# A change to a kernel

A Trainium2 kernel in Tile for eight cores. Each change is traced through the code before it is run; then its result is given, and at the end why.

## The inputs

From the reference program:

~~~python
kernel_name = 'mk_xattn_seq_d1_seqx_r4_2e50fa'
_drawn_inputs = setup_float32
def setup_float32(seed: int=0):
    np.random.seed(seed)
    _w = jnp.asarray
    def _rec_inputs():
        import jax
        import jax.numpy as jnp
        _rk = jax.random.key(0)
        x = -0.000125 + 0.9999 * jax.random.normal(jax.random.fold_in(_rk, 1), (8, 512, 512), jnp.float32)
        _lenS = 512 - jax.random.randint(jax.random.fold_in(_rk, 7), (8,), 0, max(1, 512 // 4) + 1, jnp.int32)
        _lenS2 = 1601 - jax.random.randint(jax.random.fold_in(_rk, 8), (8,), 0, max(1, 1601 // 4) + 1, jnp.int32)
        _ctx_1024P = jax.random.normal(jax.random.fold_in(_rk, 11), (8, 16, 256), jnp.float32)
        _ctx_1024c = jax.random.dirichlet(jax.random.fold_in(_rk, 511), 0.3 * jnp.ones((16,), jnp.float32), (8, 1601))
        _ctx_1024t = jnp.einsum('bsk,bkd->bsd', _ctx_1024c, _ctx_1024P)
        _ctx_1024t = _ctx_1024t * jax.lax.rsqrt(jnp.mean(jnp.square(_ctx_1024t)) + 1e-12) * 0.953939
        ctx_1024 = 4.13588e-05 + 0.999923 * (_ctx_1024t + 0.3 * jax.random.normal(jax.random.fold_in(_rk, 611), (8, 1601, 256), jnp.float32))
        return (x, ctx_1024)
    x, ctx_1024 = _rec_inputs()
    def _L0_xattn_setup():
        import jax, jax.numpy as jnp
        import numpy as np
        EPS = 1e-06
        def _rmsnorm(x, w):
            var = jnp.mean(jnp.square(x), axis=-1, keepdims=True)
            return x * jax.lax.rsqrt(var + EPS) * w
        key = jax.random.key(0)
        ks = jax.random.split(key, 6)
        B, N, M = (4, 1024, 512)
        d_model, memory_dim = (512, 256)
        hidden_states = jax.random.normal(ks[0], (B, N, d_model), dtype=jnp.float32)
        memory = jax.random.normal(ks[1], (B, M, memory_dim), dtype=jnp.float32)
        W_mem = jax.random.normal(ks[2], (d_model, memory_dim), dtype=jnp.float32) / np.sqrt(memory_dim)
        W_gate = jax.random.normal(ks[3], (d_model, 2 * d_model), dtype=jnp.float32) / np.sqrt(2 * d_model)
        b_gate = jax.random.normal(ks[4], (d_model,), dtype=jnp.float32) * 0.01
        norm_w = jnp.ones((d_model,), dtype=jnp.float32)
        return {'hidden_states': hidden_states, 'memory': memory, 'W_mem': W_mem, 'W_gate': W_gate, 'b_gate': b_gate, 'norm_w': norm_w}
    _L0_xattn_all = _L0_xattn_setup()
    _L0_xattn_in = {k: v for k, v in _L0_xattn_all.items() if k in ('W_mem', 'W_gate', 'b_gate', 'norm_w')}
    del _L0_xattn_all
    return {'x': x, 'ctx_1024': ctx_1024, 'L0_xattn_W_mem': _L0_xattn_in['W_mem'], 'L0_xattn_W_gate': _L0_xattn_in['W_gate'], 'L0_xattn_b_gate': _L0_xattn_in['b_gate'], 'L0_xattn_norm_w': _L0_xattn_in['norm_w']}
def setup_float32(seed=0):
    import zlib
    import numpy as np
    out = dict(_drawn_inputs(seed))
    spreads = {'L0_xattn_norm_w': (1.0, 0.2)}
    factors = {'L0_xattn_b_gate': 51.813}
    for name, (base, spread) in spreads.items():
        noise = np.random.default_rng([zlib.crc32(name.encode()), seed]).standard_normal(out[name].shape)
        drawn = base * np.exp(spread * noise) if base else spread * noise
        out[name] = jnp.asarray(drawn.astype(out[name].dtype))
    for name, factor in factors.items():
        out[name] = (out[name] * factor).astype(out[name].dtype)
    return out
def setup_inputs():
    return {k: jnp.asarray(v).astype(jnp.bfloat16) for k, v in setup_float32(0).items()}
~~~

## The kernel

This version passes the check below.

~~~python
import math
from concourse import bass, mybir
from concourse.libnrt import PhysicalAddress, get_dma_mask_from_physical
from concourse.masks import make_identity
from concourse.replica_groups import logical_to_physical_core_id
BF = mybir.dt.bfloat16
F32 = mybir.dt.float32
I32 = mybir.dt.int32
ACT = mybir.ActivationFunctionType
ALU = mybir.AluOpType
AX = mybir.AxisListType
ENG = mybir.EngineType
CORES = ("core_a", "core_b", "hbm")
N, D, M, E = 512, 512, 1601, 256
NJ, TAIL = 13, 65
SCALE = 1.0 / math.sqrt(D)
WARM = 17
LO_SAFE, HI_SAFE = 1e-20, 1e20
def input_shard_spec():
    return {
        "x": (CORES, None, None),
        "ctx_1024": (CORES, None, None),
        "L0_xattn_W_gate": (CORES, None),
    }
def kernel(tc, ins, outs):
    nc = tc.nc
    x, ctx = ins["x"], ins["ctx_1024"]
    w_mem, w_gate = ins["L0_xattn_W_mem"], ins["L0_xattn_W_gate"]
    b_gate, norm_w = ins["L0_xattn_b_gate"], ins["L0_xattn_norm_w"]
    out = outs[0]
    rows_of = lambda j: 128 if j < 12 else TAIL
    with (
        tc.sbuf_pool(name="sb", bufs=1) as sb,
        tc.sbuf_pool(name="wk", bufs=2) as wk,
        tc.psum_pool(name="ps", bufs=1) as ps,
    ):
        nbuf = {"w": 3, "g": 3, "mc": 2}
        def bank(tag, dt=F32):
            return ps.tile([128, 512 if dt is F32 else 1024], dt, name="bank_" + tag, tag=tag, bufs=nbuf[tag])
        ident = sb.tile([128, 128], BF, name="ident")
        xn = sb.tile([128, 4, 512], BF, name="xn")
        wm = sb.tile([128, 4, 256], BF, name="wm")
        cx = sb.tile([128, NJ, 256], BF, name="cx")
        wgs = sb.tile([64, 1024], BF, name="wgs")
        bb = sb.tile([128, 512], BF, name="bb")
        top = sb.tile([128, 128], BF, name="top")
        top1 = sb.tile([128, 128], BF, name="top1")
        nw = sb.tile([128, 512], BF, name="nw")
        ones = sb.tile([128, 128], BF, name="ones")
        xT = sb.tile([128, 4, 512], BF, name="xT")
        qT = sb.tile([128, 2, 512], BF, name="qT")
        cT = sb.tile([128, NJ, 2, 128], BF, name="cT")
        pT = sb.tile([128, NJ, 512], BF, name="pT")
        wms = sb.tile([64, 256], BF, name="wms")
        wg2T = sb.tile([128, 4, 64], BF, name="wg2T")
        mine = sb.tile([128, 8, 64], BF, name="mine")
        every = sb.tile([128, 8, 8, 64], BF, name="every")
        y = sb.tile([128, 4, 512], BF, name="y")
        land = sb.tile([128, 4, 8, 512], BF, name="land")
        xr = x[0].rearrange("(p j) d -> p j d", j=4)
        cbody = ctx[0, 0:1536, :].rearrange("(p j) e -> p j e", j=12)
        def load_c(eng, k):
            eng.dma_start(out=cx[:, 4 * k : 4 * k + 4, :], in_=cbody[:, 4 * k : 4 * k + 4, :])
        nc.sync.dma_start(out=xn[:, 0:2, 0:256], in_=xr[:, 0:2, 0:256])
        nc.scalar.dma_start(out=xn[:, 2:4, 0:256], in_=xr[:, 2:4, 0:256])
        nc.sync.dma_start(out=xn[:, :, 256:512], in_=xr[:, :, 256:512])
        nc.scalar.dma_start(out=wm[:], in_=w_mem[:, :].rearrange("(c p) e -> p c e", p=128))
        load_c(nc.sync, 0)
        nc.sync.dma_start(out=wgs[:], in_=w_gate[:, :])
        load_c(nc.sync, 1)
        load_c(nc.sync, 2)
        nc.sync.dma_start(out=cx[0:TAIL, 12, :], in_=ctx[0, 1536:1601, :])
        pid = nc.sync.partition_id()
        nc.sync.dma_start(out=wms[:], in_=w_mem[bass.ds(pid * 64, 64), :])
        def row(ap):
            return ap.rearrange("(o d) -> o d", o=1).broadcast_to([128, 512])
        nc.sync.dma_start(out=bb[:], in_=row(b_gate[:]))
        nc.sync.dma_start(out=nw[:], in_=row(norm_w[:]))
        nc.scalar.preload_act_table_set("exp_and_others")
        cc_cm = tc.collective(
            replica_groups=[list(range(8))], shared_outs=[every[:], land[:]], sems=17
        )
        with cc_cm as cc, tc.manual_schedule(engines={ENG.PE, ENG.DVE, ENG.Activation, ENG.SP}):
            nc.vector.memset(ones[:], 1.0)
            nc.vector.memset(top[:], 0.0)
            for i in range(3):
                nc.vector.memset(top[32 * i : 32 * i + 1, :], 1.0)
            nc.vector.memset(top1[:], 0.0)
            nc.vector.memset(top1[0:1, :], 1.0)
            make_identity(nc, ident[:])
            mhalf = sb.tile([128, 1], F32, name="mhalf")
            nc.gpsimd.memset(mhalf[:], -0.5)
            def tr(dst, src, n=128):
                nc.tensor.transpose(dst, src, ident[0:n, 0:n])
            def flat(ap):
                return ap.rearrange("p a b -> p (a b)")
            pd = bank("w")
            for i in range(WARM):
                nc.tensor.matmul(pd[:, 0:128], ones[:], ones[:], start=True, stop=True)
            def x_T(h):
                cs = (2 * h, 2 * h + 1)
                px = [bank("w", BF), bank("g", BF)]
                for js in ((0, 1), (2, 3)):
                    for c, p in zip(cs, px):
                        for j in js:
                            tr(p[:, j * 128 : j * 128 + 128], xn[:, j, c * 128 : (c + 1) * 128])
                nc.vector.tensor_copy(xT[:, cs[0], :], px[0][:, 0:512])
                nc.scalar.copy(xT[:, cs[1], :], px[1][:, 0:512])
            pq = [bank("mc"), bank("mc")]
            def proj(c, e):
                nc.tensor.matmul(
                    pq[e][:], wm[:, c, e * 128 : (e + 1) * 128], xT[:, c, :], start=c == 0, stop=c == 3
                )
            def ctx_T(k, tag):
                js = list(range(4 * k, min(4 * k + 4, NJ)))
                pc = bank(tag, BF)
                for i, j in enumerate(js):
                    r = rows_of(j)
                    for e in range(2):
                        o = i * 256 + e * 128
                        tr(pc[:, o : o + r], cx[0:r, j, e * 128 : (e + 1) * 128], r)
                return pc
            def ctx_ev(k, pc, lo=0, hi=1024):
                if k < 3:
                    dst = cT[:, 4 * k : 4 * k + 4, :, :].rearrange("p a b c -> p (a b c)")
                    nc.vector.tensor_copy(dst[:, lo:hi], pc[:, lo:hi])
                else:
                    nc.vector.tensor_copy(
                        cT[:, 12, :, 0:TAIL],
                        pc[:, 0:256].rearrange("p (e m) -> p e m", e=2)[:, :, 0:TAIL],
                    )
            x_T(0)
            x_T(1)
            for c in range(2):
                for e in range(2):
                    proj(c, e)
            pc = ctx_T(0, "w")
            ctx_ev(0, pc)
            for c in range(2, 4):
                for e in range(2):
                    proj(c, e)
            nc.vector.tensor_copy(qT[:, 0, :], pq[0][:])
            nc.scalar.copy(qT[:, 1, :], pq[1][:])
            pg = bank("g", BF)
            for f in range(8):
                tr(pg[:, f * 64 : f * 64 + 64], wgs[:, f * 128 : (f + 1) * 128], 64)
            for e in range(2):
                tr(pg[:, 512 + e * 64 : 576 + e * 64], wms[:, e * 128 : (e + 1) * 128], 64)
            nc.scalar.copy(flat(wg2T[:]), pg[:, 256:512])
            nc.vector.tensor_copy(flat(mine[:, 0:4, :]), pg[:, 0:256])
            nc.vector.tensor_scalar(flat(mine[:, 6:8, :]), pg[:, 512:640], 0.5, None, op0=ALU.mult)
            pc1 = ctx_T(1, "g")
            def score(j):
                r = rows_of(j)
                sc = bank("mc" if j % 5 in (1, 3) else "w")
                for e in range(2):
                    nc.tensor.matmul(
                        sc[0:r, :], cT[:, j, e, 0:r], qT[:, e, :], start=e == 0, stop=e == 1
                    )
                nc.scalar.activation(pT[0:r, j, :], sc[0:r, :], ACT.Exp, scale=SCALE)
            psum = sb.tile([128, 512], F32, name="psum")
            head = sb.tile([128, 512], BF, name="head")
            pairs = {}
            def add_pair(j):
                pairs[j] = wk.tile([128, 512], BF, name="pair")
                nc.vector.tensor_add(pairs[j][:], pT[:, j, :], pT[:, j + 1, :])
            def add_sum(j, dst=psum):
                if j == 0:
                    nc.vector.tensor_add(psum[:], pT[:, 0, :], pT[:, 1, :])
                else:
                    nc.vector.tensor_add(dst[:], psum[:], pairs[j][:])
            score(0)
            pgg = bank("g")
            for e in range(2):
                for c in range(4):
                    nc.tensor.matmul(
                        pgg[:, e * 64 : e * 64 + 64],
                        wm[:, c, e * 128 : (e + 1) * 128],
                        wg2T[:, c, :],
                        start=c == 0,
                        stop=c == 3,
                    )
            nc.vector.tensor_copy(flat(mine[:, 4:6, :]), pgg[:, 0:128])
            ctx_ev(1, pc1)
            inc = cc.remote_dma_broadcast_einops(
                every[:], mine[:], remote_sem=cc.sems[16], repeat="R p f o -> S p R f o"
            )
            cc.wait_inc(cc.sems[16], inc, acquire=[every[:]])
            score(1)
            score(2)
            add_sum(0)
            score(3)
            add_pair(2)
            score(4)
            ctx_ev(2, ctx_T(2, "g"))
            add_sum(2)
            score(5)
            add_pair(4)
            score(6)
            score(7)
            ctx_ev(3, ctx_T(3, "g"))
            add_sum(4)
            add_pair(6)
            score(8)
            add_sum(6, head)
            score(9)
            add_pair(8)
            score(10)
            score(11)
            add_pair(10)
            score(12)
            good = sb.tile([128, 8], BF, name="good")
            rc = sb.tile([128, 4], F32, name="rc")
            diag = sb.tile([128, 512], BF, name="diag")
            rden = sb.tile([128, 512], F32, name="rden")
            flag = sb.tile([1, 1], I32, name="flag")
            def query_sums(den, rows):
                for j in range(4):
                    for i, p in enumerate(rows):
                        nc.tensor.matmul(
                            den[:, j : j + 1],
                            p[:, j * 128 : (j + 1) * 128],
                            ones[0 : p.shape[0], 0:1],
                            start=i == 0,
                            stop=i == len(rows) - 1,
                        )
                return den[:, 0:4]
            def denominators():
                den = query_sums(bank("mc"), [head[:], pairs[8][:], pairs[10][:], pT[0:TAIL, 12, :]])
                nc.vector.tensor_scalar(good[:, 0:4], den, LO_SAFE, None, op0=ALU.is_ge)
                nc.vector.tensor_scalar(good[:, 4:8], den, HI_SAFE, None, op0=ALU.is_lt)
                nc.vector.reciprocal(rc[:], den)
            def judge():
                n_good = bank("mc")
                nc.tensor.matmul(n_good[:, 0:8], ones[:], good[:], start=True, stop=True)
                nc.vector.tensor_reduce(flag[:], n_good[0:1, 0:8], axis=AX.X, op=ALU.min)
            def spread():
                for j in range(4):
                    nc.vector.tensor_scalar(
                        diag[:, j * 128 : (j + 1) * 128], ident[:], rc[:, j : j + 1], None, op0=ALU.mult
                    )
            def spread_out():
                rb = bank("mc")
                nc.tensor.matmul(rb[:], ones[:], diag[:], start=True, stop=True)
                nc.scalar.copy(rden[:], rb[:])
            def shifted_softmax(safe):
                with tc.If(safe < 128):
                    for j in range(4):
                        mx = wk.tile([128, 4], F32, name="mx")
                        nm = wk.tile([128, 1], F32, name="nm")
                        for step in range(2):
                            for k in range(4):
                                n = 512 if k < 3 else TAIL
                                s = bank("w")
                                for e in range(2):
                                    keys = cT[:, 4 * k : 4 * k + 4, e, :] if k < 3 else cT[:, 12, e, 0:TAIL]
                                    dst = s[:, 0:n]
                                    if k < 3:
                                        dst = dst.rearrange("p (a b) -> p a b", a=4)
                                    nc.tensor.matmul(
                                        dst,
                                        qT[:, e, j * 128 : (j + 1) * 128],
                                        keys,
                                        start=e == 0,
                                        stop=e == 1,
                                    )
                                if step == 0:
                                    nc.vector.tensor_reduce(mx[:, k : k + 1], s[:, 0:n], axis=AX.X, op=ALU.max)
                                    continue
                                p = wk.tile([128, 512], BF, name="p")
                                nc.scalar.activation(p[:, 0:n], s[:, 0:n], ACT.Exp, scale=SCALE, bias=nm[:])
                                pp = bank("w", BF)
                                for i in range(4 if k < 3 else 1):
                                    r = rows_of(4 * k + i)
                                    tr(pp[0:r, i * 128 : (i + 1) * 128], p[:, i * 128 : i * 128 + r])
                                    nc.vector.tensor_copy(
                                        pT[0:r, 4 * k + i, j * 128 : (j + 1) * 128],
                                        pp[0:r, i * 128 : (i + 1) * 128],
                                    )
                            if step == 0:
                                m = wk.tile([128, 1], F32, name="m")
                                nc.vector.tensor_reduce(m[:], mx[:], axis=AX.X, op=ALU.max)
                                nc.vector.tensor_scalar(nm[:], m[:], -SCALE, None, op0=ALU.mult)
                    nc.vector.reciprocal(
                        rc[:], query_sums(bank("w"), [pT[0 : rows_of(m), m, :] for m in range(NJ)])
                    )
            g, av, anT, an, mc, t, u, f = {}, {}, {}, {}, {}, {}, {}, {}
            ss, rs, fn = {}, {}, {}
            def parts(j):
                return [(0, 512)] if j < 3 else [(0, 256), (256, 512)]
            def gate_x(j, steps=range(5), half=None):
                for a, b in parts(j) if half is None else parts(j)[half : half + 1]:
                    if 0 in steps:
                        g[j, a] = bank("g")
                        if j == 3:
                            nc.tensor.matmul(g[j, a][:, 0 : b - a], top1[:], bb[:, a:b], start=True, stop=False)
                    gv = g[j, a][:, 0 : b - a].rearrange("p (r o) -> p r o", o=64)
                    for c in range(4):
                        if c + 1 in steps:
                            nc.tensor.matmul(
                                gv,
                                xT[:, c, j * 128 : (j + 1) * 128],
                                every[:, a // 64 : b // 64, c, :],
                                start=j < 2 and c == 0,
                                stop=False,
                            )
            def add_bias(*js):
                for i, j in enumerate(js):
                    r = slice(32 * i, 32 * i + 32)
                    nc.tensor.matmul(g[j, 0][:], top[r, :], bb[r, :], start=j == 2, stop=False)
            def attend(j, a, b):
                for i in range(a, b):
                    e, m = divmod(i, NJ)
                    if m == 0:
                        if e == 0:
                            anT[j] = wk.tile([128, 2, 128], BF, name="anT")
                        if e == 0 or j == 3:
                            av[j, e] = bank("w")
                        else:
                            av[j, e] = av[j, 0]
                    o = 0 if j == 3 else e * 128
                    r = rows_of(m)
                    nc.tensor.matmul(
                        av[j, e][:, o : o + 128],
                        cx[0:r, m, e * 128 : (e + 1) * 128],
                        pT[0:r, m, j * 128 : (j + 1) * 128],
                        start=m == 0,
                        stop=m == NJ - 1,
                    )
            def norm(j, e=None):
                rd = rden[:, j * 128 : (j + 1) * 128]
                if e is None:
                    nc.vector.tensor_mul(
                        anT[j][:],
                        av[j, 0][:, 0:256].rearrange("p (e q) -> p e q", e=2),
                        rd.rearrange("p (o q) -> p o q", o=1).broadcast_to([128, 2, 128]),
                    )
                else:
                    nc.vector.tensor_mul(anT[j][:, e, :], av[j, e][:, 0:128], rd)
            def gate_g(j, a=0, b=512):
                gv = g[j, a][:, 0 : b - a].rearrange("p (r o) -> p r o", o=64)
                for e in range(2):
                    nc.tensor.matmul(
                        gv, anT[j][:, e, :], every[:, a // 64 : b // 64, 4 + e, :], start=False, stop=e == 1
                    )
            def mem(j, a=0, b=512):
                mc[j, a] = bank("mc" if a == 0 else "w")
                mv = mc[j, a][:, 0 : b - a].rearrange("p (r o) -> p r o", o=64)
                for e in range(2):
                    nc.tensor.matmul(
                        mv, anT[j][:, e, :], every[:, a // 64 : b // 64, 6 + e, :], start=e == 0, stop=e == 1
                    )
            def tanh(j, a=0, b=512):
                if a == 0:
                    t[j] = wk.tile([128, 512], BF, name="t")
                src = g[j, a][:, 0 : b - a]
                nc.scalar.activation(t[j][:, a:b], src, ACT.Tanh, scale=0.5)
            def gated(j, a=0, b=512):
                if a == 0:
                    u[j] = wk.tile([128, 512], BF, name="u")
                nc.vector.scalar_tensor_tensor(
                    u[j][:, a:b], t[j][:, a:b], 1.0, mc[j, a][:, 0 : b - a], op0=ALU.add, op1=ALU.mult
                )
            def fuse(j, a=0, b=512):
                if a == 0:
                    f[j] = wk.tile([128, 512], BF, name="f")
                    ss[j] = wk.tile([128, 2], F32, name="ss")
                nc.vector.tensor_add(f[j][:, a:b], u[j][:, a:b], xn[:, j, a:b])
            def square(j, a=0, b=512):
                sq = wk.tile([128, 512], BF, name="sq")
                i = a // 256
                nc.scalar.activation(
                    sq[:, a:b], f[j][:, a:b], ACT.Square, scale=1.0 / math.sqrt(D), accum_out=ss[j][:, i : i + 1]
                )
            def mean_sq(j, a=0, b=512, eps=1e-6):
                sq = wk.tile([128, 512], BF, name="sq")
                i = a // 256
                nc.vector.tensor_tensor_reduce(
                    out=sq[:, a:b], in0=f[j][:, a:b], in1=f[j][:, a:b], scale=1.0 / D,
                    scalar=eps, op0=ALU.mult, op1=ALU.add, accum_out=ss[j][:, i : i + 1],
                )
            def powr(j):
                rs[j] = wk.tile([128, 1], F32, name="rs")
                nc.gpsimd.tensor_tensor(rs[j][:], ss[j][:, 0:1], mhalf[:], op=ALU.pow)
            def rsq(j):
                rs[j] = wk.tile([128, 1], F32, name="rs")
                ve = wk.tile([128, 1], F32, name="ve")
                nc.gpsimd.tensor_scalar(ve[:], ss[j][:, 0:1], 1e-6, None, op0=ALU.add)
                nc.gpsimd.tensor_tensor(rs[j][:], ve[:], mhalf[:], op=ALU.pow)
            def weighted(j, a=0, b=512):
                if a == 0:
                    fn[j] = wk.tile([128, 512], BF, name="fn")
                nc.vector.tensor_mul(fn[j][:, a:b], f[j][:, a:b], nw[:, a:b])
            def scaled(j, a=0, b=512):
                nc.vector.tensor_scalar(y[:, j, a:b], fn[j][:, a:b], rs[j][:], None, op0=ALU.mult)
            o = out[:, :, :].rearrange("r (p j) d -> p j r d", j=4)
            groups = [
                [[1], [2, 3], [4, 5], [6, 7]],
                [[1, 2, 3], [4, 5], [6, 7]],
                [[1, 2, 3], [4, 5], [6, 7]],
                [[1], [2], [3], [4, 5], [6], [7]],
            ]
            def sem_of(j, part):
                return cc.sems[sum(len(g) for g in groups[:j]) + part]
            def send(j):
                for arm in tc.SwitchCoreId([ENG.Pool, ENG.SP], n=256):
                    rank = arm.logical % 8
                    base = arm.logical - rank
                    par = arm.node_id_4 & 1
                    phys = [logical_to_physical_core_id(base + r, par, trn_type="TRN2") for r in range(8)]
                    masks = [get_dma_mask_from_physical(p, phys[0]) for p in phys]
                    if rank == 0:
                        if j == 0:
                            cc.wait_entry_barrier(synchronizes=[land[:]])
                        def own():
                            nc.sync.dma_start(out=o[:, j, 0, :], in_=y[:, j, :])
                        def theirs(i, part):
                            ranks = groups[i][part]
                            r0, r1 = ranks[0], ranks[-1] + 1
                            cc.wait_inc(
                                sem_of(i, part),
                                sum(bin(masks[r]).count("1") for r in ranks),
                                acquire=[land[:, i, r0:r1, :]],
                            )
                            nc.sync.dma_start(out=o[:, i, r0:r1, :], in_=land[:, i, r0:r1, :])
                        own()
                        if j == 3:
                            theirs(2, 2)
                        for part in range(2 if j == 2 else len(groups[j])):
                            theirs(j, part)
                    else:
                        pa = PhysicalAddress.from_phys(phys[0])
                        (part,) = [i for i, ranks in enumerate(groups[j]) if rank in ranks]
                        cc.remote_dma(
                            land[:, j, rank, :],
                            y[:, j, :],
                            remote_sem=sem_of(j, part),
                            pid=pa.pnc,
                            routing_id=pa.rid,
                            dma_engine_mask=masks[rank],
                        )
            gate_x(0, (0, 1, 2, 3))
            denominators()
            gate_x(0, (4,))
            gate_x(1, (0, 1))
            judge()
            gate_x(1, (2, 3, 4))
            safe = nc.values_load(
                flag[:],
                engines={ENG.PE, ENG.DVE, ENG.Activation},
                min_val=0,
                max_val=128,
                skip_runtime_bounds_check_because="a count of 128 flags, only compared, never an address",
            )
            shifted_softmax(safe)
            spread()
            attend(0, 0, 11)
            spread_out()
            attend(0, 11, 26)
            norm(0)
            gate_x(2, (0,))
            add_bias(0, 1, 2)
            attend(1, 0, 5)
            gate_g(0)
            tanh(0)
            mem(0)
            gated(0)
            attend(1, 5, 26)
            fuse(0)
            norm(1)
            square(0)
            rsq(0)
            weighted(0)
            attend(2, 0, 11)
            gate_g(1)
            tanh(1)
            mem(1)
            scaled(0)
            send(0)
            gated(1)
            fuse(1)
            square(1)
            rsq(1)
            attend(2, 11, 26)
            norm(2)
            weighted(1)
            gate_x(2, (1, 2, 3, 4))
            gate_g(2)
            tanh(2)
            mem(2)
            scaled(1)
            send(1)
            gated(2)
            attend(3, 0, 26)
            norm(3, 0)
            fuse(2)
            mean_sq(2)
            norm(3, 1)
            weighted(2)
            powr(2)
            gate_x(3, half=0)
            gate_x(3, (0, 1, 2), half=1)
            scaled(2)
            send(2)
            gate_g(3, 0, 256)
            tanh(3, 0, 256)
            mem(3, 0, 256)
            gate_x(3, (3, 4), half=1)
            gate_g(3, 256, 512)
            tanh(3, 256, 512)
            nc.scalar.preload_act_table_set("sqrt_and_others")
            mem(3, 256, 512)
            gated(3, 0, 256)
            fuse(3, 0, 256)
            mean_sq(3, 0, 256)
            gated(3, 256, 512)
            fuse(3, 256, 512)
            mean_sq(3, 256, 512, 0.0)
            rt = wk.tile([128, 1], F32, name="rt")
            nc.scalar.activation(rt[:], ss[3][:, 1:2], ACT.Sqrt, bias=ss[3][:, 0:1])
            weighted(3, 0, 512)
            rs[3] = wk.tile([128, 1], F32, name="rs")
            nc.vector.reciprocal(rs[3][:], rt[:])
            scaled(3, 0, 512)
            send(3)
~~~

## The check

Each version is built for the chip and then run in the instruction-level simulator with its race detector on. The run must end, and the outputs must be finite and agree with the reference within bounds. A version can fail by a data race, a semaphore race, a deadlock, NaN or inf, wrong values, a read of memory that it has not written, or a refusal by the build. The simulator fills memory that was never written with NaN and refuses most reads of bytes that still belong to an earlier tile. Tile gives a tile its slot at its first write; tiles of one tag take their slots in the order in which the code first writes them, while other ready work may be reordered; a deadlock over slots is found when the kernel is built.

## Change 1, to the kernel above

~~~diff
--- before.py
+++ after.py
@@ -78,7 +78,7 @@
         nc.sync.dma_start(out=nw[:], in_=row(norm_w[:]))
         nc.scalar.preload_act_table_set("exp_and_others")
         cc_cm = tc.collective(
-            replica_groups=[list(range(8))], shared_outs=[every[:], land[:]], sems=17
+            replica_groups=[list(range(8))], shared_outs=[every[:], land[:]], sems=19
         )
         with cc_cm as cc, tc.manual_schedule(engines={ENG.PE, ENG.DVE, ENG.Activation, ENG.SP}):
             nc.vector.memset(ones[:], 1.0)
@@ -396,8 +396,8 @@
             o = out[:, :, :].rearrange("r (p j) d -> p j r d", j=4)
             groups = [
                 [[1], [2, 3], [4, 5], [6, 7]],
-                [[1, 2, 3], [4, 5], [6, 7]],
-                [[1, 2, 3], [4, 5], [6, 7]],
+                [[1], [2, 3], [4, 5], [6, 7]],
+                [[1], [2, 3], [4, 5], [6, 7]],
                 [[1], [2], [3], [4, 5], [6], [7]],
             ]
             def sem_of(j, part):
@@ -512,8 +512,8 @@
             mem(3, 256, 512)
             gated(3, 0, 256)
             fuse(3, 0, 256)
+            gated(3, 256, 512)
             mean_sq(3, 0, 256)
-            gated(3, 256, 512)
             fuse(3, 256, 512)
             mean_sq(3, 256, 512, 0.0)
             rt = wk.tile([128, 1], F32, name="rt")
~~~

### Trace

1. The hunks.
 - `sems=17` becomes `sems=19`: the collective's semaphore list now has indices 0 to 18.
 - `groups[1]` and `groups[2]` go from three parts to four. This touches `sem_of`, the `part` each sender picks, and the slices of `land` and `o` in `theirs`.
 - `gated(3, 256, 512)` moves ahead of `mean_sq(3, 0, 256)`, both on the Vector engine. It touches `u[3]`, `t[3]`, `mc[3, 256]` and the tag `sq`.

2. The semaphore numbers, by hand from `cc.sems[sum(len(g) for g in groups[:j]) + part]`. Before, the lengths were 4, 3, 3, 6, so the bases were 0, 4, 7, 10 and the last index was 15. Now the lengths are 4, 4, 4, 6 and the bases are 0, 4, 8, 12. Block 0 uses 0..3, block 1 uses 4..7, block 2 uses 8..11 and block 3 uses 12..17. All of these are below 19, so no index is out of range; index 18 has no user.

3. Does any of these meet another user? The weight exchange has a literal index: `remote_sem=cc.sems[16]` and `cc.wait_inc(cc.sems[16], inc, acquire=[every[:]])`. Block 3, part 4 is 12 + 4 = 16, and `groups[3][4]` is `[6]`. Rank 6's `send(3)` therefore increments semaphore 16 on rank 0, the same semaphore that counts the arrivals of `every` there. Before, block 3's part 4 was index 14 and 16 belonged to the exchange alone.

4. Can the two uses be ordered by a chain? On rank 0 the first wait on 16 needs arrivals from all senders. Rank 6's later increment follows rank 6's own wait on its own copy of semaphore 16. That shows that rank 0's broadcast reached rank 6; it does not show that, say, rank 3's broadcast reached rank 0, nor that rank 0 passed its wait.
 The printed `cc.wait_entry_barrier(synchronizes=[land[:]])` sits in rank 0's arm at `j == 0`. Whatever it signals, no printed line makes rank 6's `send(3)` wait for rank 0's acquire of `every`. Rank 0's later waits on blocks 0 to 2 are receives and send nothing back.
 So rank 6's block 3 increment may count toward rank 0's first wait in place of a late broadcast. The Trainium skill's page on DMA gives this hazard for two DMAs in flight on one semaphore: the wait can pass on the other's increments while its own data has not all landed. Here the two increments come from different cores, and nothing orders them against the wait.

5. The receiving loop, run by hand on rank 0. `send(0)`: `len(groups[0])` = 4, parts 0..3. `send(1)`: parts 0..3, rows 1, 2:4, 4:6, 6:8, all covered. `send(2)`: `range(2 if j == 2 else ...)` gives parts 0 and 1, rows 1 and 2:4. `send(3)`: `theirs(2, 2)` gives rows 4:6 of block 2, then parts 0..5 of block 3.
 Part 3 of block 2, ranks 6 and 7, is never called. Semaphore 11 is incremented by ranks 6 and 7 and no wait takes it. `land[:, 2, 6:8, :]` is never stored, so `o[:, 2, 6:8, :]` has no writer: the senders' arm stores nothing to `out`. That is a second fault, on every schedule.

6. The senders. Rank 6 in block 2: `(part,) = [...]` finds the one part 3, as does rank 7; each rank 1..7 appears in exactly one part of each block, so the unpacking holds. Masks and counts are taken from the same lists on both sides, so the expected count of each awaited part agrees.

7. The Vector reorder. `gated(3, 256, 512)` reads `t[3][:, 256:512]`, written by `tanh(3, 256, 512)`, and `mc[3, 256]`, written by `mem(3, 256, 512)`; both are issued earlier. `u[3]` was made by `gated(3, 0, 256)`. `mean_sq(3, 0, 256)` reads `f[3][:, 0:256]`, written by `fuse(3, 0, 256)` two Vector instructions earlier, and Tile places that dependency. The order of `sq` first writes is unchanged. This hunk is harmless.

8. Weighing. Two faults stand. The missing store of two ranks' rows in block 2 is certain. The sharing of semaphore 16 is in the program structure, and the race detector would meet it during the run: rank 0's wait for `every` can be met by increments from the broadcast or from rank 6's last block. The unawaited increments on semaphore 11 also lack an order with whatever clears it, though that clear is not printed. The forecast is a semaphore race, with NaN in the output as the nearest alternative.

Verdict before the run: it fails with a semaphore race (chance of passing: 2 in 100).

### Result

The version failed with a semaphore race.

~~~text
concourse.bass_interp.WorkerRaceCondition: Worker process crashed during simulation: 1 (exit code 1)
Worker 1 raised bass_rust.SemaphoreRace: core 6 (I-2402) increments semaphore 117:collective_16_88 from 16 to 24 and is ordered neither after PE's earlier waits for it nor after every update those waits counted: on hardware it may be what one of them saw instead.
~~~

## Trying a fix

Step 3 found it: `collective_16` is `cc.sems[16]`. The counted 16 is the weight exchange, eight senders adding 2 each; core 6's block 3 part 4 then raises it to 24. The exchange needs an index of its own, the unused 18. Step 5's missing part 3 needs its wait and store too.

~~~diff
--- before.py
+++ after.py
@@ -184,7 +184,7 @@
             ctx_ev(1, pc1)
             inc = cc.remote_dma_broadcast_einops(
-                every[:], mine[:], remote_sem=cc.sems[16], repeat="R p f o -> S p R f o"
+                every[:], mine[:], remote_sem=cc.sems[18], repeat="R p f o -> S p R f o"
             )
-            cc.wait_inc(cc.sems[16], inc, acquire=[every[:]])
+            cc.wait_inc(cc.sems[18], inc, acquire=[every[:]])
             score(1)
             score(2)
@@ -426,6 +426,6 @@
                         own()
                         if j == 3:
-                            theirs(2, 2)
-                        for part in range(2 if j == 2 else len(groups[j])):
+                            theirs(2, 3)
+                        for part in range(3 if j == 2 else len(groups[j])):
                             theirs(j, part)
                     else:
~~~

Blocks 0 to 3 use indices 0 to 17 and the exchange uses 18, so all 19 semaphores have one use each. `send(2)` now takes parts 0 to 2 and `send(3)` takes part 3 of block 2, so every row of `land` is awaited and stored once. The total of 19 already built. The remaining risk is an order in the finer parts or the moved `gated` that no printed line shows, and it looks small. Chance of passing: 93 in 100.

The patched version passed the check.

The pass confirms both repairs together; neither was run alone, and the patched version was not run on a chip. The new index cures the sharing without adding an order, and the last part of block 2 stays deferred to `send(3)`. Nothing of the change is given up. The forecast's "every row of `land` is awaited and stored once" is too wide: row 0 is not used, since `own()` stores rank 0's rows from `y`.

## Why change 1 failed

The rule is the message's: a remote increment must be ordered after the earlier waits on its semaphore or after every update that those waits counted. Before the change, index 16 had the exchange as its one use.

The second fault has a rule of its own: each part of a block needs one `theirs` call, or its rows of `out` have no writer.

In this run the reported race does no shown harm: the increment comes at the end of the kernel, with the count already 16; on hardware, as the message puts it, it may be what one of the earlier waits saw instead.

The trace in hindsight. Step 3 decided it, and step 4 showed that no printed line orders the two uses, which the message confirms. Step 5's second fault is right from the code; no run showed it, since the race was raised first. Step 8's remark on a clear of semaphore 11 rested on lines not printed, and the message does not touch it.

To carry over. When a list that numbers semaphores by running sum grows, recompute every index against literal indices such as `cc.sems[16]`, and check that every loop bound written for the old part count still reaches the last part.
